# A change to a kernel

A Trainium2 kernel in Tile. Each change is traced through the code before it is run; then its result is given, and at the end why.

## The kernel

This version passes the check below. Parts that the changes do not touch are left out, as marked.

~~~python
from contextlib import ExitStack
import concourse.bass as bass
import concourse.tile as tile
from concourse import mybir
from concourse._compat import with_exitstack
from concourse.masks import make_identity
F32 = mybir.dt.float32
BF16 = mybir.dt.bfloat16
I32 = mybir.dt.int32
AF = mybir.ActivationFunctionType
ALU = mybir.AluOpType
AX = mybir.AxisListType
PSUM = bass.MemoryType.PSUM
DRAM = bass.MemoryType.DRAM
P = 128
# ... lines 16 to 36 left out
):
    nc = tc.nc
    N, D = x.shape
    (E,) = src.shape
    H, C = attn_l.shape
    KC = D // P
    WT = 2
    WN = WT * P
    NW = -(-N // WN)
    NT = NW * WT
    ET = -(-E // P)
    EG = -(-ET // P)
    U = -(-E // (NW * P)) + 2
    assert EG * P >= ET + U and N <= E and D == H * C
    DA = D + 2 * H
    const = ctx.enter_context(tc.tile_pool(name="const", bufs=1))
    work = ctx.enter_context(tc.tile_pool(name="work", bufs=2))
    psum = ctx.enter_context(tc.tile_pool(name="psum", bufs=2, space=PSUM))
    dram = ctx.enter_context(tc.tile_pool(name="dram", bufs=1, space=DRAM))
# ... lines 56 to 71 left out
    rows = const.tile([P, NT, D], F32, name="rows")
# ... lines 73 to 80 left out
    with tc.tile_pool(name="prep", bufs=1) as prep:
# ... lines 82 to 136 left out
        ends = prep.tile([P, EG, NW], F32, name="ends")
        nc.vector.scalar_tensor_tensor(ends, number, 1.0, may, op0=ALU.add, op1=ALU.mult)
# ... lines 139 to 154 left out
    with tc.tile_pool(name="deg", bufs=1) as deg:
# ... lines 156 to 167 left out
        count = psum.tile([P, NT], F32, name="po")
        B = 16
        for t0 in range(0, ET, B):
            n = min(B, ET - t0)
            hot_p = deg.tile([P, B, P], BF16, name="hot_p", bufs=2)
            hot_t = deg.tile([P, B, NT], BF16, name="hot_t", bufs=2)
# ... lines 174 to 180 left out
        root = deg.tile([P, NT], F32, name="root")
        nc.scalar.activation(root, count, AF.Sqrt, bias=1.0)
        nc.vector.reciprocal(dinv, root)
    def load_x(w, name):
        t = work.tile([P, WT, D], F32, name=name, bufs=3)
        n0, n1 = w * WN, min((w + 1) * WN, N)
# ... lines 187 to 221 left out
    def to_table(ht, w_sb, w, table):
        for c in range(WT):
            po = psum.tile([P, D], F32, name="po")
            times(ht, w_sb, c, po)
            t = w * WT + c
            nc.vector.tensor_scalar(rows[:, t, :], po, dinv[:, t:t + 1], None, op0=ALU.mult)
        nc.gpsimd.dma_start(table[w * WN:(w + 1) * WN, :].rearrange("(c p) d -> p c d", p=P),
                            rows[:, w * WT:(w + 1) * WT, :])
    def add_edges(table):
        with tc.tile_pool(name="edges", bufs=2) as ep:
            for w in range(NW):
# ... lines 233 to 237 left out
                with tc.For_i(first, end, U) as t:
                    to = ep.tile([P, U], F32, name="to")
                    nc.vector.tensor_scalar(to, dst_t[:, bass.ds(t, U)], float(-w * WN), None,
                                            op0=ALU.add)
                    frm = ep.tile([P, U], I32, name="frm")
                    nc.vector.tensor_copy(frm, src_t[:, bass.ds(t, U)])
                    acc = [psum.tile([P, D], F32, name=f"acc{c}", bufs=1) for c in range(WT)]
                    for j in range(U):
                        got = ep.tile([P, D], F32, name="got", bufs=16)
                        nc.gpsimd.indirect_dma_start(
                            out=got, out_offset=None, in_=table[:],
                            in_offset=bass.IndirectOffsetOnAxis(ap=frm[:, j:j + 1], axis=0))
                        hot = ep.tile([P, WN], F32, name="hot", bufs=4)
                        nc.vector.tensor_scalar(hot, iota_n, to[:, j:j + 1], None,
                                                op0=ALU.is_equal)
# ... lines 253 to 255 left out
                    for c in range(WT):
                        r = rows[:, w * WT + c, :]
                        nc.vector.tensor_add(r, r, acc[c])
    def received(w, bias):
        h = work.tile([P, WT, D], F32, name="h")
        for c in range(WT):
            t = w * WT + c
            nc.vector.scalar_tensor_tensor(h[:, c, :], rows[:, t, :], dinv[:, t:t + 1], bias,
                                           op0=ALU.mult, op1=ALU.add)
        return h
    for w in range(NW):
# ... lines 267 to 273 left out
        for m in range(KC):
            nc.scalar.activation(h1[:, m, :], pm[:, m, :], AF.Identity, bias=bp[:, m:m + 1])
# ... lines 276 to 278 left out
    wo = load_w(w_post, "wo")
    b2r = load_row(b2, "b2r")
    bor = load_row(b_post, "bor")
    wg = const.tile([P, KC, DA], F32, name="wg")
    nc.scalar.dma_start(wg[:, :, :D], w_gat.rearrange("(k p) n -> p k n", p=P))
    for i, a in enumerate((attn_l, attn_r)):
        ar = load_row(a.rearrange("h c -> (h c)"), f"attn{i}")
        for k in range(KC):
            prod = work.tile([P, H, C], F32, name="prod")
            nc.vector.tensor_mul(prod.rearrange("p h c -> p (h c)"), wg[:, k, :D], ar)
            nc.vector.tensor_reduce(wg[:, k, D + i * H:D + (i + 1) * H], prod, AX.X, ALU.add)
# ... lines 290 to 293 left out
    for w in range(NW):
        xb = load_x(w, "xt")
        for c in range(WT):
            nc.gpsimd.tensor_tensor(xb[:, c, :], xb[:, c, :], bor, ALU.add)
        ht = relu_turned(received(w, b2r))
        for c in range(WT):
            po = psum.tile([P, D], F32, name="po")
            times(ht, wo, c, po)
            nc.vector.tensor_add(rows[:, w * WT + c, :], po, xb[:, c, :])
        ht = relu_turned(normed(rows[:, w * WT:(w + 1) * WT, :]))
        got = work.tile([P, WT, DA], F32, name="xa")
        for c in range(WT):
            pm = psum.tile([P, DA], F32, name="pm")
            times(ht, wg, c, pm)
            nc.scalar.activation(got[:, c, :], pm, AF.Copy)
        nc.sync.dma_start(table3[w * WN:(w + 1) * WN, :].rearrange("(c p) d -> p c d", p=P), got)
    G = 7
    left = table3[:].rearrange("n (a h) -> (n a) h", h=H)
    with tc.tile_pool(name="att", bufs=2) as ap:
        for t0 in range(0, NT, G):
            g = min(G, NT - t0)
            xa = ap.tile([P, G, DA], F32, name="xg", bufs=3)
            al = ap.tile([P, G, H], F32, name="al", bufs=3)
            for j in range(g):
                nc.gpsimd.indirect_dma_start(
                    out=xa[:, j, :], out_offset=None, in_=table3[:],
                    in_offset=bass.IndirectOffsetOnAxis(ap=dst_i[:, t0 + j:t0 + j + 1], axis=0))
                nc.gpsimd.indirect_dma_start(
                    out=al[:, j, :], out_offset=None, in_=left,
                    in_offset=bass.IndirectOffsetOnAxis(ap=al_i[:, t0 + j:t0 + j + 1], axis=0))
            s = ap.tile([P, G, H], F32, name="s")
            nc.vector.tensor_add(s[:, :g, :], al[:, :g, :], xa[:, :g, D + H:])
            nc.vector.scalar_tensor_tensor(s[:, :g, :], s[:, :g, :], SLOPE, s[:, :g, :],
                                           op0=ALU.mult, op1=ALU.max)
            m = ap.tile([P, G], F32, name="m")
            nc.vector.tensor_reduce(m[:, :g], s[:, :g, :], AX.X, ALU.max)
            nc.vector.tensor_sub(s[:, :g, :], s[:, :g, :],
                                 m[:, :g, None].to_broadcast([P, g, H]))
            nc.scalar.activation(s[:, :g, :], s[:, :g, :], AF.Exp)
            nc.vector.tensor_reduce(m[:, :g], s[:, :g, :], AX.X, ALU.add)
            nc.vector.reciprocal(m[:, :g], m[:, :g])
            nc.vector.tensor_mul(s[:, :g, :], s[:, :g, :],
                                 m[:, :g, None].to_broadcast([P, g, H]))
            res = ap.tile([P, G, D], F32, name="res", bufs=3)
            for j in range(g):
                part = ap.tile([P, H, C], F32, name="part")
                nc.vector.tensor_mul(part, xa[:, j, :D].rearrange("p (h c) -> p h c", h=H),
                                     s[:, j, :, None].to_broadcast([P, H, C]))
                mix = ap.tile([P, C], F32, name="mix")
                nc.vector.tensor_reduce(mix, part.rearrange("p h c -> p c h"), AX.X, ALU.add)
                nc.vector.tensor_add(res[:, j, :].rearrange("p (h c) -> p h c", h=H),
                                     rows[:, t0 + j, :].rearrange("p (h c) -> p h c", h=H),
                                     mix[:, None, :].to_broadcast([P, H, C]))
            n0, n1 = t0 * P, min((t0 + g) * P, N)
            k, r = divmod(n1 - n0, P)
            if k:
                nc.sync.dma_start(out[n0:n0 + k * P, :].rearrange("(c p) d -> p c d", p=P),
                                  res[:, :k, :])
            if r:
                nc.sync.dma_start(out[n0 + k * P:n1, :], res[:r, k, :])
def fast_path(
# ... lines 355 to 358 left out
    src: bass.AP,
# ... lines 360 to 365 left out
    b2: bass.AP,
    w_post: bass.AP,
    b_post: bass.AP,
# ... lines 369 to 372 left out
):
    nc = tc.nc
    N, D = x.shape
    (E,) = src.shape
    H, C = attn_l.shape
    KC = D // P
    J = 14
    CE = J * P
    NCH = -(-E // CE)
    NT = -(-N // P)
    assert D == H * C
    M = 112
    LAG = 96
    OFF = 2 * LAG + P
    BW = OFF + P
    D1 = D + 4
    DA = D + 2 * H
    DR = D + H
    G = 7
    NG = NT // G
    assert NG * G == NT
    nj = [min(J, -(-(E - c * CE) // P)) for c in range(NCH)]
    complete = [min(max((M * c - LAG) // P, 0), NT) for c in range(NCH)] + [NT]
    assert NCH <= P and complete[NCH - 1] >= NT - 2
    const = ctx.enter_context(tc.tile_pool(name="fconst", bufs=1))
    dram = ctx.enter_context(tc.tile_pool(name="fdram", bufs=1, space=DRAM))
    table1 = dram.tile([NT * P, D1], F32, name="ftable1")
    table2 = dram.tile([NT * P, D], F32, name="ftable2")
    kept_x = dram.tile([NT * P, D], F32, name="kept_x")
    AC = -(-N // CE)
    XW = (M * (AC - 1) + OFF + P - 1) // P + 1
# ... lines 404 to 409 stand in the diff
    nc.gpsimd.iota(iota_w, pattern=[[1, P]], base=0, channel_multiplier=0,
                   allow_small_or_imprecise_dtypes=True)
    eps = const.tile([P, 1], F32, name="feps")
    nc.vector.memset(eps, EPS)
    warm = const.tile([P, 1], F32, name="warm")
    nc.scalar.activation(warm, eps, AF.Sqrt)
    src_t = const.tile([P, NCH, J], I32, name="fsrc_t")
    to_t = const.tile([P, NCH, J], F32, name="to_t")
    offs = const.tile([1, NCH], I32, name="offs")
    dinv = const.tile([P, NT], F32, name="fdinv")
    dinv2 = const.tile([P, NT], F32, name="fdinv2")
    root_t = const.tile([NT, P], F32, name="root_t")
    base_b = const.tile([P, NCH], F32, name="base_b")
    row_i = const.tile([P, AC], I32, name="row_i")
    keeps = const.tile([NCH, 2], F32, name="keeps")
    counted = const.tile([1, 1], F32, name="fcounted")
    lane = const.tile([P, 1], F32, name="lane")
    nc.gpsimd.iota(lane, pattern=[[0, 1]], base=0, channel_multiplier=1,
                   allow_small_or_imprecise_dtypes=True)
    wf = const.tile([P, KC, D], F32, name="wf")
    bb = const.tile([2, D], F32, name="bb")
    with tc.tile_pool(name="fprep", bufs=1) as prep:
# ... lines 432 to 437 left out
        CP = [c_of[k + 1] - c_of[k] for k in range(NPT)]
        Q = [n // L for n in CP]
        I = J * max(Q)
        BLOCK = 4 * max(CP)
        JB = [min(BLOCK // n, J) for n in CP]
        NA = NT * P // LB
        AW = [(n * M + NL) // LB + 2 for n in CP]
        AW = [n + n % 2 for n in AW]
        assert all(n % L == 0 for n in CP) and M % LB == 0 and max(AW) <= 256
        a_of = [max(M * c - LAG, 0) // LB for c in c_of[:-1]]
        w_of = [0] + [((M * c - LAG) // P) // G * G for c in c_of[1:-1]] + [NT]
        last = E - (NCH - 1) * CE
        def load_edges(e, pad, name):
            t = prep.tile([NCH, CE], I32, name=name)
            if last < CE:
                nc.vector.memset(t[:, last:], pad)
            some = (NCH - 1) // 16 * 16
            for c0, c1 in ((0, some), (some, NCH - 1)):
                nc.sync.dma_start(t[c0:c1, :],
                                  e[c0 * CE:c1 * CE].rearrange("(c e) -> c e", e=CE))
            nc.sync.dma_start(t[NCH - 1:NCH, :last], e[None, (NCH - 1) * CE:])
# ... lines 459 to 468 left out
        def load_x(g):
            n0, n1 = g * G * P, min((g + 1) * G * P, N)
            xt = prep.tile([P, G, D1], F32, name="fxt", bufs=XB)
            nc.gpsimd.memset(xt[:, :, D:], 0.0)
            k, r = divmod(n1 - n0, P)
            if k < G:
                nc.gpsimd.memset(xt[:, k:, :], 0.0)
            nc.sync.dma_start(xt[:, :k, :D],
                              x[n0:n0 + k * P, :].rearrange("(c p) d -> p c d", p=P))
            if r:
                nc.sync.dma_start(xt[:r, k, :D], x[n0 + k * P:n1, :])
            xs.append(xt)
        XB = 11
        for g in range(XB):
            load_x(g)
            if g == 1:
                src_r = load_edges(src, 0, "fsrc_r")
# ... lines 486 to 511 left out
        low_i = prep.tile([NCH, J], I32, name="low_i")
        nc.vector.tensor_scalar(low_i, dst_r.rearrange("c (j e) -> c j e", e=P)[:, :, 0],
                                ~(LB - 1), None, op0=ALU.bitwise_and)
        low = prep.tile([NCH, J], F32, name="low")
        nc.vector.tensor_copy(low, low_i)
        near = prep.tile([NCH, CE], F32, name="near_f")
        nc.vector.tensor_tensor(near.rearrange("c (j e) -> c j e", e=P),
                                dst_r.rearrange("c (j e) -> c j e", e=P),
                                low[:, :, None].to_broadcast([NCH, J, P]), ALU.subtract)
        by_kq = prep.tile([NCH, NPT, max(Q)], F32, name="by_kq")
        nc.vector.tensor_reduce(by_kq, perm, AX.X, ALU.add)
        by_kl = prep.tile([NCH, NPT, L], F32, name="by_kl")
        nc.vector.tensor_reduce(by_kl, perm.rearrange("c k q l -> c k l q"), AX.X, ALU.add)
        low_q = [prep.tile([NCH, J, q], F32, name=f"low_q{k}") for k, q in enumerate(Q)]
        for k, q in enumerate(Q):
            nc.gpsimd.tensor_mul(low_q[k], low[:, :, None].to_broadcast([NCH, J, q]),
                                 by_kq[:, k, None, :q].to_broadcast([NCH, J, q]))
        base = prep.tile([NCH, 1], F32, name="base")
        nc.vector.tensor_copy(base, dst_r[:, 0:1])
        to_f = prep.tile([NCH, CE], F32, name="fto_f")
        nc.vector.tensor_scalar(to_f, dst_r, base, None, op0=ALU.subtract)
        near_t = prep.tile([P, J, NCH], BF16, name="near_t")
        deg = prep.tile([P, NT], F32, name="fdeg")
        root = prep.tile([P, NT], F32, name="froot")
# ... lines 536 to 542 left out
        mean_i = prep.tile([NCH, 1], I32, name="mean_i")
# ... lines 544 to 547 left out
        nc.gpsimd.tensor_scalar(off, off, float(P * NT), None, op0=ALU.min)
# ... lines 549 to 552 left out
        nc.gpsimd.tensor_scalar(keeps[:, 1:2], keeps[:, 1:2], float(NL), float(P), op0=ALU.add,
                                op1=ALU.min)
        nc.gpsimd.tensor_scalar(ok[:, 0:1], off, 0.0, None, op0=ALU.is_ge)
        nc.gpsimd.tensor_scalar(ok[:, 1:2], off, float(OFF), None, op0=ALU.is_le)
        for i in range(2):
            nc.gpsimd.tensor_mul(keeps[:, 0:1], keeps[:, 0:1], ok[:, i:i + 1])
        nc.gpsimd.tensor_scalar(off, off, 0.0, float(OFF), op0=ALU.max, op1=ALU.min)
        with tc.tile_pool(name="wpsum", bufs=2, space=PSUM) as psum:
            wpt = prep.tile([P, KC, D], F32, name="wpt")
            for k in range(KC):
# ... lines 563 to 566 left out
                nc.scalar.activation(wpt[:, k, :], pt, AF.Copy)
            for i in range(KC):
# ... lines 569 to 572 left out
                nc.scalar.activation(wf[:, i, :], pw, AF.Copy)
# ... lines 574 to 577 left out
            nc.scalar.activation(bb[:1, :], pw[:1, :], AF.Copy)
        with tc.tile_pool(name="fpsum", bufs=2, space=PSUM) as psum, \
                tc.tile_pool(name="cpsum", bufs=1, space=PSUM) as cpsum:
# ... lines 581 to 585 left out
            def turned(rows, t, copy):
                for j0 in range(0, J, 4):
                    n = min(4, J - j0)
                    pt = psum.tile([P, 4, NCH], F32, name="ft")
                    for j in range(j0, j0 + n):
                        nc.tensor.transpose(pt[:, j - j0, :], rows[:, j * P:(j + 1) * P],
                                            ident[:NCH, :NCH])
                    copy(t[:, j0:j0 + n, :], pt[:, :n, :])
            def by_act(o, i):
                nc.scalar.activation(o, i, AF.Copy)
            turned(near, near_t, by_act)
            a_bf = prep.tile([I, NPT, L], BF16, name="a_bf")
            pa = psum.tile([I, NPT, L], F32, name="ft")
            for k, q in enumerate(Q):
                nc.tensor.matmul(pa[:J * q, k, :], low_q[k].rearrange("c j q -> c (j q)"),
                                 by_kl[:, k, :], start=True, stop=True)
                nc.scalar.activation(a_bf[:J * q, k, :], pa[:J * q, k, :], AF.Copy,
                                     scale=1.0 / LB, bias=-float(a_of[k]))
            turned(to_f, to_t.rearrange("p c j -> p j c"), by_act)
            src_f = prep.tile([NCH, CE], F32, name="fsrc_f")
            def turn_src():
                nc.scalar.activation(src_f, src_r, AF.Copy)
                turned(src_f, src_t.rearrange("p c j -> p j c"), by_act)
            parts = {}
            def count_block(k, j0):
                m = min(JB[k], J - j0)
                n, q_n, rows = CP[k], Q[k], J * Q[k]
                hot = prep.tile([P, R * BLOCK], BF16, name="hot_r", bufs=2)
                hot = hot[:, :R * m * n].rearrange("p (r j c) -> p r j c", j=m, c=n)
                near = near_t[:, None, j0:j0 + m, c_of[k]:c_of[k + 1]]
                nc.vector.tensor_tensor(
                    hot, near.to_broadcast([P, R, m, n]),
                    iota_r[:, :, :m * n].rearrange("p r (j c) -> p r j c", c=n), ALU.is_equal)
                if j0 == 0:
                    parts[k] = cpsum.tile([I, R, L], F32, name="tiles", bufs=2)[:rows]
                for j in range(m):
                    for q in range(q_n):
                        i = (j0 + j) * q_n + q
                        nc.tensor.matmul(parts[k], slide[:, I - 1 - i:I - 1 - i + rows],
                                         hot[:, :, j, q * L:(q + 1) * L], start=(i == 0),
                                         stop=(i == rows - 1))
            def place(k):
                rows, aw = J * Q[k], AW[k]
                tiles = prep.tile([I, R, L], BF16, name="tiles_b", bufs=2)[:rows]
                nc.scalar.activation(tiles, parts[k], AF.Copy)
                hot = prep.tile([I, L * max(AW)], BF16, name="hot_n", bufs=2)
                hot = hot[:rows, :L * aw].rearrange("i (l a) -> i l a", a=aw)
                nc.vector.tensor_tensor(hot, a_bf[:rows, k, :, None].to_broadcast([rows, L, aw]),
                                        iota_a[:rows, :, :aw], ALU.is_equal)
# ... lines 635 to 647 left out
                for r0, a0 in ((0, w0 * BQ), (R, w0 * BQ - 1)):
                    a, end = max(a0, 0), a0 + nw * BQ
                    while a < end:
                        i, o = divmod(a, 512)
# ... lines 652 to 659 left out
            def stats(g):
# ... lines 661 to 666 left out
                nc.scalar.activation(sc[:, w0:w0 + G], mv[:, w0:w0 + G, 1], AF.Sqrt, bias=eps)
            def norms(k):
                w0, w1 = w_of[k], w_of[k + 1]
                nc.vector.tensor_scalar(deg[:, w0:w1], parts[k][:, :w1 - w0], 1.0, None,
                                        op0=ALU.add)
                nc.scalar.activation(root[:, w0:w1], deg[:, w0:w1], AF.Sqrt)
                nc.vector.reciprocal(sc[:, w0:w1], sc[:, w0:w1])
                nc.vector.reciprocal(dinv[:, w0:w1], root[:, w0:w1])
                nc.vector.tensor_mul(sc[:, w0:w1], sc[:, w0:w1], dinv[:, w0:w1])
                nc.vector.scalar_tensor_tensor(nb[:, w0:w1], mv[:, w0:w1, 0], -1.0, sc[:, w0:w1],
                                               op0=ALU.mult, op1=ALU.mult)
                to_scale.extend(range(w0 // G, w1 // G))
            to_scale = []
            def scale(both):
                g = to_scale.pop(0)
                t = xs[g]
                nc.gpsimd.tensor_copy(t[:, :, D], dinv[:, g * G:(g + 1) * G])
                for i in range(G):
                    w = g * G + i
                    h = t[:, i, :D]
                    if both and i % 2:
                        nc.vector.tensor_scalar(h, h, sc[:, w:w + 1], nb[:, w:w + 1],
                                                op0=ALU.mult, op1=ALU.add)
                        nc.vector.tensor_scalar(h, h, 0.0, None, op0=ALU.max)
                    else:
                        nc.scalar.activation(h, h, AF.Relu, bias=nb[:, w:w + 1],
# ... lines 693 to 695 left out
                if g + XB < NG:
                    load_x(g + XB)
            stats(0)
            blocks = [(k, j0) for k in range(NPT) for j0 in range(0, J, JB[k])]
            for s, (k, j0) in enumerate(blocks):
                count_block(k, j0)
                if s + 1 < NG:
                    stats(s + 1)
                if j0 + JB[k] >= J:
                    place(k)
                if k and (j0 == JB[k] or JB[k] >= J):
# ... lines 707 to 716 left out
        psum = wpsum.enter_context(tc.tile_pool(name="kpsum", bufs=1, space=PSUM))
# ... lines 718 to 720 left out
        some = prep.tile([P, 1], F32, name="degs")
        nc.vector.tensor_reduce(some, deg, AX.X, ALU.add)
        nc.tensor.transpose(pk[:, 1, :], some, ident)
        nc.vector.tensor_reduce(counted, pk[:, 1, :], AX.X, ALU.add)
        nc.vector.tensor_scalar(counted, counted, float(E + NT * P), None, op0=ALU.is_equal)
        wide = prep.tile([NCH, P], F32, name="wide")
        nc.vector.tensor_copy(wide, base.to_broadcast([NCH, P]))
        pb = psum.tile([P, NCH], F32, name="fb")
        nc.tensor.matmul(pb, wide, ident[:NCH, :NCH], start=True, stop=True)
        nc.vector.tensor_copy(base_b, pb)
        nc.vector.tensor_scalar(row_i, base_b[:, :AC], lane, float(XW * P - 1), op0=ALU.add,
                                op1=ALU.min)
# ... lines 733 to 743 stand in the diff
        far = work.tile([P, 2, NCH], F32, name="far2", bufs=1)
        nc.vector.tensor_reduce(far[:, 0, :], to_t, AX.X, ALU.min)
        c, (n, r) = NCH - 1, divmod(last, P)
        nc.vector.tensor_reduce(far[:, 1, :c], to_t[:, :c, :], AX.X, ALU.max)
        nc.vector.tensor_reduce(far[:, 1, c:], to_t[:, c, None, :n], AX.X, ALU.max)
        if r:
            nc.vector.tensor_tensor(far[:r, 1, c:], far[:r, 1, c:], to_t[:r, c, n:n + 1], ALU.max)
        pt = psum.tile([P, KC + 1, P], F32, name="fpt", bufs=1)
        for i in range(2):
            nc.tensor.transpose(pt[:NCH, i, :], far[:, i, :], ident)
        ends = work.tile([NCH, 2], F32, name="far_ends", bufs=1)
        nc.vector.tensor_reduce(ends[:, 0:1], pt[:NCH, 0, :], AX.X, ALU.min)
        nc.vector.tensor_reduce(ends[:, 1:2], pt[:NCH, 1, :], AX.X, ALU.max)
        nc.vector.tensor_scalar(ends[:, 0:1], ends[:, 0:1], 0.0, None, op0=ALU.is_ge)
        nc.vector.tensor_tensor(ends[:, 1:2], ends[:, 1:2], keeps[:, 1:2], ALU.is_lt)
        nc.vector.tensor_mul(ends[:, 0:1], ends[:, 0:1], ends[:, 1:2])
        nc.vector.tensor_mul(ends[:, 0:1], ends[:, 0:1], keeps[:, 0:1])
        nc.tensor.transpose(pt[:1, 2, :NCH], ends[:, 0:1], ident[:NCH, :NCH])
        kept = work.tile([1, 1], F32, name="n_kept", bufs=1)
        nc.vector.tensor_reduce(kept, pt[:1, 2, :NCH], AX.X, ALU.add)
        nc.vector.tensor_add(kept, kept, counted)
        nc.vector.tensor_scalar(bad_row, kept, -1.0, float(NCH + 1), op0=ALU.mult, op1=ALU.add)
# ... lines 766 to 773 stand in the diff
            for k in range(KC):
                prod = work.tile([P, H, C], F32, name="fprod", bufs=1)
                nc.vector.tensor_mul(prod.rearrange("p h c -> p (h c)"), wg[:, k, :D], ar)
                nc.vector.tensor_reduce(wg[:, k, D + i * H:D + (i + 1) * H], prod, AX.X,
                                        ALU.add)
    def convolve(ep, table, stride, width, ahead, with_sum, psum, prepare, finish):
        state = {"w": 0, "n": 0}
        due, taken = [], {}
        new_rows = [max(min(P, NT * P - P * w - BW), 0) for w in range(NT)]
        def at(t, step, fills=None, then=None):
            d = {"t": t, "n": state["n"], "step": step, "fills": fills, "then": then}
            state["n"] += 1
            due.append(d)
            return d
        def do(d):
            if d in due:
                due.remove(d)
                if d["fills"]:
                    if taken.get(d["fills"]) is not None:
                        do(taken[d["fills"]])
                    taken[d["fills"]] = d["then"]
# ... lines 795 to 801 left out
        def new_buf():
            buf = work.tile([P, KC, BW], F32, name="buf", bufs=4)
            sbuf = work.tile([1, BW], F32, name="sbuf", bufs=4) if with_sum else None
            return buf, sbuf
        def load_rows(n0, n):
# ... lines 807 to 809 left out
            nc.sync.dma_start(s[:n, :], table[n0:n0 + n, :])
            return s
        def turn_sums(rows, i, v):
            for k in range(KC):
                nc.tensor.transpose(v["pt"][:, i * KC + k, :], rows[:, k * P:(k + 1) * P], ident)
            if with_sum:
                nc.tensor.transpose(v["ps"][:, i, :], rows[:, D:D + 1], ident)
        def new_turned(v):
            v["pt"] = psum.tile([P, 2 * KC, P], F32, name="fturn", bufs=1)
            if with_sum:
                v["ps"] = psum.tile([1, 2, P], F32, name="fsum", bufs=1)
        state["buf"] = new_buf()
        for n0 in range(0, BW, P):
            v, n = {}, min(P, BW - n0)
            new_turned(v)
            turn_sums(load_rows(n0, n), 0, v)
            nc.vector.tensor_copy(state["buf"][0][:, :, n0:n0 + n], v["pt"][:, :KC, :n])
            if with_sum:
                nc.vector.tensor_copy(state["buf"][1][:, n0:n0 + n], v["ps"][:, 0, :n])
        def ready(w):
            if w < NT:
# ... lines 831 to 838 stand in the diff
            nc.vector.tensor_tensor(h[:, :n, :], iota_p[:, None, :].to_broadcast([P, n, P]),
                                    to_t[:, c, :n, None].to_broadcast([P, n, P]), ALU.is_equal)
            return h
        def close(c, acc, t):
            sb = work.tile([P, width], F32, name="fsums", bufs=3)
            nc.scalar.activation(sb, acc, AF.Copy)
            v = {}
            near = c + 3 >= NCH
            def turn(_):
                new_turned(v)
                turn_sums(sb, 0, v)
                if complete[c + 1] > state["w"] and state["next"][1] is not None:
                    turn_sums(state["next"][1], 1, v)
            def add(now):
                buf, sbuf = state["buf"]
                off = nc.values_load(offs[0:1, c:c + 1], engines=(mybir.EngineType.DVE,),
                                     min_val=0, max_val=OFF,
                                     skip_runtime_bounds_check_because="clamped on the chip")
                b = buf[:, :, bass.ds(off, P)]
                nc.vector.tensor_add(b, b, v["pt"][:, :KC, :])
                if with_sum:
                    b = sbuf[:, bass.ds(off, P)]
                    nc.vector.tensor_add(b, b, v["ps"][:, 0, :])
                shift(now)
            def shift(now):
                w = state["w"]
                if w == complete[c + 1]:
# ... lines 866 to 872 stand in the diff
                    if rows is None:
                        nc.vector.memset(nxt[:, :, BW - P:], 0.0)
                    else:
                        nc.vector.tensor_copy(nxt[:, :, BW - P:], v["pt"][:, KC:, :])
                    if with_sum:
                        nc.vector.tensor_copy(nxs[:, :BW - P], sbuf[:, P:])
                        if rows is None:
                            nc.vector.memset(nxs[:, BW - P:], 0.0)
                        else:
                            nc.vector.tensor_copy(nxs[:, BW - P:], v["ps"][:, 1, :])
                    state["buf"] = nxt, nxs
                then = None
                for i, (o, step, fills) in reversed(list(enumerate(steps))):
                    then = at(now + (i + 1 if near else o), lambda _, step=step: step(), fills, then)
                state["w"] += 1
                ready(w + 1)
                if state["w"] < complete[c + 1]:
                    shift(now)
            at(t + (1 if c + 1 == NCH else 4 if near else 8), turn)
            at(t + (2 if c + 1 == NCH else 6 if near else 13), add)
        tiles = [(c, j) for c in range(NCH) for j in range(nj[c])]
        hots = {0: hot_of(0)}
        for t, (c, j) in enumerate(tiles):
            if j == 0:
                acc = psum.tile([P, width], F32, name="facc", bufs=2 if not with_sum else 3)
            if j == 0:
                gots = ep.tile([P, J, stride], F32, name="fgot", bufs=ahead)
            got = gots[:, j, :]
            nc.gpsimd.indirect_dma_start(
                out=got, out_offset=None, in_=table[:],
                in_offset=bass.IndirectOffsetOnAxis(ap=src_t[:, c, j:j + 1], axis=0))
# ... lines 904 to 911 left out
    def in_psum(psum, w, name, shape, other, other_shape, bufs=1):
        if w + 1 < NT:
            return psum.tile(shape, F32, name=name, bufs=1)
        return psum.tile(other_shape, F32, name=other, bufs=bufs)
    def fills(w, name):
        return name if w + 1 < NT else name + "_last"
    def prepare1(work, w):
        fs = work.tile([2, P], F32, name="fins", bufs=4)
        nc.sync.dma_start(fs[1:2, :], root_t[w:w + 1, :])
        return fs
    def finish1(work, psum, w, buf, sbuf, fs):
        nc.vector.tensor_copy(fs[:1, :], sbuf[:, :P])
        v = {}
        def d():
            po = v["po"] = in_psum(psum, w, "fpo", [P, D], "facc", [P, D + 1], 3)[:, :D]
            for k in range(KC):
                nc.tensor.matmul(po, buf[:, k, :P], wf[:, k, :], start=(k == 0), stop=False)
            nc.tensor.matmul(po, fs, bb, start=False, stop=True)
        def e():
            o = work.tile([P, D], F32, name="fo", bufs=3)
            nc.scalar.activation(o, v["po"], AF.Relu, scale=dinv2[:, w:w + 1])
            nc.scalar.dma_start(table2[w * P:(w + 1) * P, :], o)
            if w == 0:
                load_late(work)
                check_chunks(work, psum)
        return [(6, d, fills(w, "fpo")), (10, e, None)]
    with tc.tile_pool(name="psum1", bufs=1, space=PSUM) as psum, \
# ... lines 939 to 973 stand in the diff
                                           op0=ALU.mult, op1=ALU.add)
            nc.sync.dma_start(kept_x[w * P:(w + 1) * P, :], x2)
            st = work.tile([P, 6], F32, name="st2")
            nc.vector.bn_stats(st, x2)
            mv = v["mv"] = work.tile([P, 2], F32, name="mv2")
            nc.vector.bn_aggr(mv, st)
            v["sc"] = work.tile([P, 1], F32, name="sc2")
            nc.scalar.activation(v["sc"], mv[:, 1:2], AF.Sqrt, bias=eps)
        def h():
            nc.vector.reciprocal(v["sc"], v["sc"])
            v["nb"] = work.tile([P, 1], F32, name="nb2")
            nc.vector.scalar_tensor_tensor(v["nb"], v["mv"][:, 0:1], -1.0, v["sc"],
                                           op0=ALU.mult, op1=ALU.mult)
            v["h"] = work.tile([P, D], F32, name="h2")
            nc.scalar.activation(v["h"], v["x2"], AF.Relu, bias=v["nb"], scale=v["sc"])
        def i():
            pt = v["pt2"] = in_psum(psum, w, "fpt", [P, KC, P], "fturn", [P, 2 * KC, P])
            for k in range(KC):
                nc.tensor.transpose(pt[:, k, :], v["h"][:, k * P:(k + 1) * P], ident)
        def k():
            v["ht"] = work.tile([P, KC, P], F32, name="ht2")
# ... lines 995 to 1014 stand in the diff
        nc.sync.dma_start(to_all, dst[c * CE:(c + 1) * CE].partition_broadcast(P))
        return to_all
    def turn_hots(pool, c, to_all, bufs):
        hot_t[c] = pool.tile([P, CE], F32, name="hot_t", bufs=bufs)
        nc.vector.tensor_scalar(hot_t[c], to_all, base_b[:, c:c + 1], lane,
# ... lines 1020 to 1093 stand in the diff
                                  res[:, :k, :])
# ... lines 1095 to 1102 stand in the diff
                mix(g - 2)
def kernel_body(tc, *args):
    nc = tc.nc
    with tc.tile_pool(name="flag", bufs=1) as flag:
        bad = flag.tile([1, 1], I32, name="bad")
        with ExitStack() as ctx:
            with tc.manual_schedule():
                fast_path(ctx, tc, bad, *args)
        n_bad = nc.values_load(bad[0:1, 0:1], min_val=0, max_val=1 << 20,
                               skip_runtime_bounds_check_because="a count of chunks")
        with tc.If(n_bad > 0):
            with ExitStack() as ctx:
                general_path(ctx, tc, *args)
_INS = ['x', 'src', 'dst', 'L0_gnn_W_pre', 'L0_gnn_b_pre', 'L0_gnn_W1', 'L0_gnn_b1', 'L0_gnn_W2',
# ... lines 1117 to 1136 left out
~~~

## The check

Each version is built for the chip and then run in the instruction-level simulator with its race detector on. The run must end, and the outputs must be finite and agree with the reference within bounds. A version can fail by a data race, a semaphore race, a deadlock, NaN or inf, wrong values, a read of memory that it has not written, or a refusal by the build. The simulator fills memory that was never written with NaN and refuses most reads of bytes that still belong to an earlier tile. Tile gives a tile its slot at its first write; tiles of one tag take their slots in the order in which the code first writes them, while other ready work may be reordered; a deadlock over slots is found when the kernel is built.

## Change 1, to the kernel above

~~~diff
--- before.py
+++ after.py
@@ -404,6 +404,9 @@
     assert AC * J == NT and AC * CE <= E and XW < NT
     table_r = dram.tile([XW * P, DR], F32, name="table_r")
     table_l = dram.tile([NT * P, H], F32, name="table_l")
+    LW = 3
+    table_e = dram.tile([NT * P, H], F32, name="table_e")
+    roots = dram.tile([NT, P], F32, name="roots")
     ident = const.tile([P, P], F32, name="fident")
     make_identity(nc, ident)
     iota_w = const.tile([P, P], F32, name="iota_w")
@@ -733,11 +736,12 @@
         pr = psum.tile([NT, P], F32, name="fr")
         nc.tensor.transpose(pr, root, ident)
         nc.vector.tensor_copy(root_t, pr)
+        nc.sync.dma_start(roots, root_t)
         wpsum.close()
     wb = const.tile([P, KC, D], F32, name="fwb")
     wo = const.tile([P, KC, D], F32, name="fwo")
-    b2r = const.tile([1, D], F32, name="fb2r")
-    bor = const.tile([1, D], F32, name="fbor")
+    b2c = const.tile([P, KC], F32, name="fb2c")
+    bob = const.tile([P, D], F32, name="fbob")
     wg = const.tile([P, KC, DA], F32, name="fwg")
     def check_chunks(work, psum):
         last = E - (NCH - 1) * CE
@@ -766,8 +770,8 @@
     def load_late(work):
         for t, w in ((wb, w2), (wo, w_post), (wg[:, :, :D], w_gat)):
             nc.scalar.dma_start(t, w.rearrange("(k p) n -> p k n", p=P))
-        nc.scalar.dma_start(b2r, b2[None, :])
-        nc.scalar.dma_start(bor, b_post[None, :])
+        nc.scalar.dma_start(b2c, b2.rearrange("(k p) -> p k", p=P))
+        nc.scalar.dma_start(bob, b_post.partition_broadcast(P))
         for i, a in enumerate((attn_r, attn_l)):
             ar = work.tile([P, D], F32, name="far", bufs=1)
             nc.scalar.dma_start(ar, a.rearrange("h c -> (h c)").partition_broadcast(P))
@@ -831,8 +835,12 @@
                 n = new_rows[w]
                 state["next"] = prepare(w), load_rows(P * w + BW, n) if n else None
         ready(0)
-        iota_p = psum.tile([P, P], F32, name="iota_p", bufs=1)
+        const_p = psum.tile([P, P if with_sum else P + D], F32, name="iota_p", bufs=1)
+        iota_p = const_p[:, :P]
         nc.vector.tensor_copy(iota_p, iota_w)
+        if not with_sum:
+            state["bias"] = const_p[:, P:]
+            nc.vector.tensor_copy(state["bias"], bob)
         def hot_of(c):
             n = nj[c]
             h = ep.tile([P, J, P], F32, name="fhot", bufs=3)
@@ -866,7 +874,7 @@
                     return
                 buf, sbuf = state["buf"]
                 pre, rows = state["next"]
-                steps = finish(w, buf, sbuf, pre)
+                steps = finish(w, buf, sbuf, pre, state.get("bias"))
                 if w + 1 < NT:
                     nxt, nxs = new_buf()
                     nc.vector.tensor_copy(nxt[:, :, :BW - P], buf[:, :, P:])
@@ -939,35 +947,38 @@
             tc.tile_pool(name="edges1", bufs=1) as ep, \
             tc.tile_pool(name="fwork1", bufs=2) as work:
         convolve(ep, table1, D1, D + 1, 4, True, psum, lambda w: prepare1(work, w),
-                 lambda w, b, s, pre: finish1(work, psum, w, b, s, pre))
+                 lambda w, b, s, pre, _: finish1(work, psum, w, b, s, pre))
     def prepare2(work, w):
         n = min(P, N - w * P)
-        rm = work.tile([1, P], F32, name="rm", bufs=4)
-        nc.sync.dma_start(rm, root_t[w:w + 1, :])
-        xb = work.tile([P, D], F32, name="fxb", bufs=4)
+        rb = work.tile([P, P], F32, name="rb", bufs=4)
+        nc.sync.dma_start(rb, roots[w:w + 1, :].rearrange("a p -> (a p)").partition_broadcast(P))
+        xb = work.tile([P, D], F32, name="fxb", bufs=3)
         if n < P:
             nc.vector.memset(xb, 0.0)
         nc.sync.dma_start(xb[:n, :], x[w * P:w * P + n, :])
-        return rm, xb
-    def finish2(work, psum, w, buf, pre):
-        v = {"rm": pre[0], "x": pre[1]}
+        return rb, xb
+    def finish2(work, psum, w, buf, pre, bias):
+        v = {"root": pre[0], "x": pre[1]}
         def d():
             pz = in_psum(psum, w, "fpz", [P, D], "facc", [P, D], 2)
             pz = v["pz"] = pz.rearrange("p (k n) -> p k n", k=KC)
             for m in range(KC):
                 for k in range(KC):
                     nc.tensor.matmul(pz[:, m, :], wb[:, k, m * P:(m + 1) * P], buf[:, k, :P],
-                                     start=(k == 0), stop=False)
-                nc.tensor.matmul(pz[:, m, :], b2r[:, m * P:(m + 1) * P], v["rm"],
-                                 start=False, stop=True)
+                                     start=(k == 0), stop=(k == KC - 1))
         def e():
+            y = work.tile([P, KC, P], F32, name="fy", bufs=1)
+            for m in range(KC):
+                nc.vector.scalar_tensor_tensor(y[:, m, :], v["root"], b2c[:, m:m + 1],
+                                               v["pz"][:, m, :], op0=ALU.mult, op1=ALU.add)
             v["z"] = work.tile([P, KC, P], F32, name="fz", bufs=2)
-            nc.scalar.activation(v["z"], v["pz"], AF.Relu)
+            nc.scalar.activation(v["z"], y, AF.Relu)
+            nc.vector.tensor_add(v["x"], v["x"], bias)
         def f():
             po = v["po"] = in_psum(psum, w, "fpo", [P, D], "facc", [P, D], 2)
             for m in range(KC):
-                nc.tensor.matmul(po, v["z"][:, m, :], wo[:, m, :], start=(m == 0), stop=False)
-            nc.tensor.matmul(po, v["rm"], bor, start=False, stop=True)
+                nc.tensor.matmul(po, v["z"][:, m, :], wo[:, m, :], start=(m == 0),
+                                 stop=(m == KC - 1))
         def g():
             x2 = v["x2"] = work.tile([P, D], F32, name="fx2", bufs=3)
             nc.vector.scalar_tensor_tensor(x2, v["po"], dinv[:, w:w + 1], v["x"],
@@ -995,20 +1006,37 @@
             nc.scalar.activation(v["ht"], v["pt2"][:, :KC, :], AF.Copy)
         d0 = 0 if w < XW else DR
         def q():
-            px = in_psum(psum, w, "fpx", [P, DA], "iota_p", [P, P])
+            px = in_psum(psum, w, "fpx", [P, DA], "iota_p", [P, P + D])
             px = v["px"] = px[:, d0:] if w + 1 < NT else px[:, :H]
             for k in range(KC):
                 nc.tensor.matmul(px, v["ht"][:, k, :], wg[:, k, d0:],
                                  start=(k == 0), stop=(k == KC - 1))
         def r():
-            xa = work.tile([P, DA], F32, name="fxa")
+            if w < NT - LW:
+                xa = work.tile([P, DA], F32, name="fxa")
+            else:
+                xa = lates[w]
             nc.scalar.activation(xa[:, d0:], v["px"], AF.Copy)
             nc.scalar.dma_start(table_l[w * P:(w + 1) * P, :], xa[:, DR:])
+            if w < NT - LW:
+                nc.scalar.dma_start(table_e[w * P:(w + 1) * P, :], xa[:, DR:])
             if w < XW:
                 nc.scalar.dma_start(table_r[w * P:(w + 1) * P, :], xa[:, :DR])
-        return [(6, d, fills(w, "fpz")), (8, e, None), (12, f, fills(w, "fpo")), (14, g, None),
-                (16, h, None), (20, i, fills(w, "fpt")), (22, k, None),
-                (26, q, fills(w, "fpx")), (28, r, None)]
+        steps = [(6, d, fills(w, "fpz")), (8, e, None), (12, f, fills(w, "fpo")), (14, g, None),
+                 (16, h, None), (20, i, fills(w, "fpt")), (22, k, None),
+                 (26, q, fills(w, "fpx")), (28, r, None)]
+        t = w - FROM
+        if 0 <= t < J:
+            if t == 0:
+                own_rows(0)
+            def ends():
+                px = v["ends"] = in_psum(psum, w, "fpx", [P, DA], None, None)[:, :DR]
+                nc.tensor.matmul(px, hot_t[0][:, t * P:(t + 1) * P], rows[0], start=True,
+                                 stop=True)
+            def copied():
+                nc.scalar.activation(early[t // G][:, t % G, :], v["ends"], AF.Copy)
+            steps += [(32, ends, "fpx"), (34, copied, None)]
+        return steps
     hot_t = {}
     def load_ends(pool, c, bufs):
         to_all = pool.tile([P, CE], I32, name="to_all", bufs=bufs)
@@ -1020,74 +1048,115 @@
                                 op0=ALU.subtract, op1=ALU.is_equal)
     ap = ctx.enter_context(tc.tile_pool(name="fatt", bufs=2))
     rows = [ap.tile([P, DR], F32, name="rows", bufs=AC) for c in range(AC)]
-    EARLY = 3
+    EARLY = 2
+    FROM = 40
+    assert J % G == 0 and FROM > XW + 2 and FROM + J < NT - LW
+    lates = {w: ap.tile([P, DA], F32, name="fxl", bufs=LW) for w in range(NT - LW, NT)}
+    early = [ap.tile([P, G, DR], F32, name="fxe", bufs=J // G) for g in range(J // G)]
+    hot_l = [ap.tile([P, CE], F32, name="hot_l", bufs=LW) for i in range(LW)]
+    def own_rows(c):
+        nc.gpsimd.indirect_dma_start(
+            out=rows[c], out_offset=None, in_=table_r[:],
+            in_offset=bass.IndirectOffsetOnAxis(ap=row_i[:, c:c + 1], axis=0))
     with tc.tile_pool(name="psum2", bufs=1, space=PSUM) as psum, \
             tc.tile_pool(name="edges2", bufs=1) as ep, \
             tc.tile_pool(name="fwork2", bufs=2) as work:
         for c in range(EARLY):
             turn_hots(ap, c, load_ends(work, c, 1), EARLY)
+        none = work.tile([P, LW, H], F32, name="none", bufs=1)
+        nc.vector.memset(none, 0.0)
+        nc.sync.dma_start(table_e[(NT - LW) * P:, :].rearrange("(w p) h -> p w h", p=P), none)
+        from_all = work.tile([P, CE], I32, name="to_all", bufs=1)
+        nc.sync.dma_start(from_all, src[:CE].partition_broadcast(P))
+        for i in range(LW):
+            nc.vector.tensor_scalar(hot_l[i], from_all, float((NT - LW + i) * P), lane,
+                                    op0=ALU.subtract, op1=ALU.is_equal)
         convolve(ep, table2, D, D, 4, False, psum, lambda w: prepare2(work, w),
-                 lambda w, b, s, pre: finish2(work, psum, w, b, pre))
-        for c in range(AC):
-            nc.gpsimd.indirect_dma_start(
-                out=rows[c], out_offset=None, in_=table_r[:],
-                in_offset=bass.IndirectOffsetOnAxis(ap=row_i[:, c:c + 1], axis=0))
+                 lambda w, b, s, pre, bias: finish2(work, psum, w, b, pre, bias))
+        for c in range(1, AC):
+            own_rows(c)
     with tc.tile_pool(name="fmixes", bufs=2) as mp, \
             tc.tile_pool(name="apsum", bufs=1, space=PSUM) as psum:
-        late = {c: load_ends(mp, c, AC - EARLY) for c in range(EARLY, AC)}
+        late = {c: load_ends(mp, c, 3) for c in range(EARLY, EARLY + 3)}
+        def turn_late(c):
+            if c in late:
+                turn_hots(mp, c, late[c], 3)
+                if c + 3 < AC:
+                    late[c + 3] = load_ends(mp, c + 3, 3)
         ends, kept = {}, {}
+        groups = [(t, G) for t in range(0, NT - G, G)] + [(NT - G, 4), (NT - 3, 3)]
+        assert G == 7 and J % G == 0
         def keep(g):
+            t0, n = groups[g]
             kept[g] = mp.tile([P, G, D], F32, name="fxr", bufs=3)
-            nc.sync.dma_start(kept[g], kept_x[g * G * P:(g + 1) * G * P, :].rearrange(
+            nc.sync.dma_start(kept[g][:, :n, :], kept_x[t0 * P:(t0 + n) * P, :].rearrange(
                 "(c p) d -> p c d", p=P))
+        def missing(g):
+            px = psum.tile([P, G, H], F32, name="lacks", bufs=1)
+            for i in range(G):
+                t = groups[g][0] + i
+                for k in range(LW):
+                    nc.tensor.matmul(px[:, i, :], hot_l[k][:, t * P:(t + 1) * P],
+                                     lates[NT - LW + k][:, DR:], start=(k == 0),
+                                     stop=(k == LW - 1))
+            return px
         def ends_of(g):
+            t0, n = groups[g]
+            if t0 < J:
+                ends[g] = early[g]
+                if g + 1 == J // G:
+                    turn_late(1)
+                return
             xa = ends[g] = mp.tile([P, G, DR], F32, name="fxg", bufs=4)
-            for i in range(G):
-                c, j = divmod(g * G + i, J)
-                if j == 0 and c + 1 in late:
-                    turn_hots(mp, c + 1, late[c + 1], AC - EARLY)
-                px = psum.tile([P, DR], F32, name="fends", bufs=3)
+            for i in range(n):
+                c, j = divmod(t0 + i, J)
+                if j == 0:
+                    turn_late(c + 1)
+                px = psum.tile([P, DR], F32, name="fends", bufs=2)
                 nc.tensor.matmul(px, hot_t[c][:, j * P:(j + 1) * P], rows[c], start=True,
                                  stop=True)
                 nc.scalar.activation(xa[:, i, :], px, AF.Copy)
         def mix(g):
-            xa, xr, t0 = ends.pop(g), kept.pop(g), g * G
+            (t0, n), xa, xr = groups[g], ends.pop(g)[:, :groups[g][1], :], kept.pop(g)
+            xr = xr[:, :n, :]
             al = mp.tile([P, G, H], F32, name="fal", bufs=4)
-            for i in range(G):
+            for i in range(n):
                 c, j = divmod(t0 + i, J)
                 nc.gpsimd.indirect_dma_start(
-                    out=al[:, i, :], out_offset=None, in_=table_l[:],
+                    out=al[:, i, :], out_offset=None, in_=(table_l if c else table_e)[:],
                     in_offset=bass.IndirectOffsetOnAxis(ap=src_t[:, c, j:j + 1], axis=0))
-            s = mp.tile([P, G, H], F32, name="fs")
-            nc.vector.tensor_add(s, al, xa[:, :, D:])
+            s = mp.tile([P, G, H], F32, name="fs")[:, :n, :]
+            nc.vector.tensor_add(s, al[:, :n, :], xa[:, :, D:])
+            if t0 < J:
+                nc.vector.tensor_add(s, s, missing(g))
             nc.vector.scalar_tensor_tensor(s, s, SLOPE, s, op0=ALU.mult, op1=ALU.max)
-            m = mp.tile([P, G], F32, name="fm")
+            m = mp.tile([P, G], F32, name="fm")[:, :n]
             nc.vector.tensor_reduce(m, s, AX.X, ALU.max)
-            nc.vector.tensor_sub(s, s, m[:, :, None].to_broadcast([P, G, H]))
+            nc.vector.tensor_sub(s, s, m[:, :, None].to_broadcast([P, n, H]))
             nc.scalar.activation(s, s, AF.Exp)
             nc.vector.tensor_reduce(m, s, AX.X, ALU.add)
             nc.vector.reciprocal(m, m)
-            share = psum.tile([P, G, H], F32, name="share", bufs=1)
-            nc.vector.tensor_mul(share, s, m[:, :, None].to_broadcast([P, G, H]))
+            share = psum.tile([P, G, H], F32, name="share", bufs=1)[:, :n, :]
+            nc.vector.tensor_mul(share, s, m[:, :, None].to_broadcast([P, n, H]))
             xh = xa[:, :, :D].rearrange("p g (h c) -> p g h c", h=H)
             h2 = H // 2
-            near = mp.tile([P, h2, G, C], F32, name="near")
+            near = mp.tile([P, h2, G, C], F32, name="near")[:, :, :n, :]
             far = psum.tile([P, h2, 512], F32, name="far", bufs=1)
-            far = far[:, :, :G * C].rearrange("p h (g c) -> p h g c", c=C)
+            far = far[:, :, :n * C].rearrange("p h (g c) -> p h g c", c=C)
             for v, o in ((near, 0), (far, h2)):
                 nc.vector.tensor_mul(v.rearrange("p h g c -> p g h c"), xh[:, :, o:o + h2, :],
-                                     share[:, :, o:o + h2, None].to_broadcast([P, G, h2, C]))
-            some = mp.tile([P, G, C], F32, name="some")
+                                     share[:, :, o:o + h2, None].to_broadcast([P, n, h2, C]))
+            some = mp.tile([P, G, C], F32, name="some")[:, :n, :]
             nc.vector.tensor_add(some, near[:, 0], far[:, 0])
-            more = psum.tile([P, G, C], F32, name="more", bufs=1)
+            more = psum.tile([P, G, C], F32, name="more", bufs=1)[:, :n, :]
             nc.vector.tensor_add(more, near[:, 1], far[:, 1])
-            mixed = psum.tile([P, G, C], F32, name="fmix", bufs=1)
+            mixed = psum.tile([P, G, C], F32, name="fmix", bufs=1)[:, :n, :]
             nc.vector.tensor_add(mixed, some, more)
-            res = mp.tile([P, G, D], F32, name="fres", bufs=2)
+            res = mp.tile([P, G, D], F32, name="fres", bufs=2)[:, :n, :]
             nc.vector.tensor_add(res.rearrange("p g (h c) -> p g h c", h=H),
                                  xr.rearrange("p g (h c) -> p g h c", h=H),
-                                 mixed[:, :, None, :].to_broadcast([P, G, H, C]))
-            n0, n1 = t0 * P, min((t0 + G) * P, N)
+                                 mixed[:, :, None, :].to_broadcast([P, n, H, C]))
+            n0, n1 = t0 * P, min((t0 + n) * P, N)
             k, r = divmod(n1 - n0, P)
             if k:
                 nc.sync.dma_start(out[n0:n0 + k * P, :].rearrange("(c p) d -> p c d", p=P),
@@ -1095,8 +1164,8 @@
             if r:
                 nc.sync.dma_start(out[n0 + k * P:n1, :], res[:r, k, :])
         assert H == 4
-        for g in range(NG + 2):
-            if g < NG:
+        for g in range(len(groups) + 2):
+            if g < len(groups):
                 keep(g)
                 ends_of(g)
             if g >= 2:
~~~

### Trace

1. Hunks in order.
- 404: adds `LW = 3`, DRAM `table_e` [NT*P, H] and `roots` [NT, P].
- 733: DMA `root_t` to `roots`; `b2c` [P, KC] and `bob` [P, D] replace two [1, D] rows.
- 766: loads them.
- 831: `iota_p` PSUM tile widens to P + D in convolve 2 and holds `bob` as `state["bias"]`.
- 866: `finish` gets a fifth argument.
- 939: `rb` replaces `rm`, `fxb` 4 to 3 bufs, bias matmuls dropped, `fy` added.
- 995: `r` uses `lates` and `table_e`; windows 40..53 gain `ends` and `copied` on `fpx`.
- 1020: `EARLY` 2, `lates`, `early`, `hot_l`, `own_rows`; mixing over `groups`, `missing`, `lacks`; `fends` 3 to 2 bufs.

2. Numbers. `assert H == 4` and the 512-wide `far` with G*C columns suit C = 64, D = 256, KC = 2, DA = 264, DR = 260. NT is a multiple of 14, `FROM + J < NT - LW` asks NT > 57, and `complete[NCH-1] >= NT-2` binds E to N. N = 12500, E = 200000 satisfies all: NT = 98, AC = 7, NCH = 112, XW = (672+447)//128+1 = 9, 40 > 11, 54 < 95. These serve as a worked example; the real sizes are not printed.

3. Bias algebra. Before, `pz` gained b2[m*P+p]*root[n]. Now `y = root*b2c + pz`, with `rb` holding root[n] on every partition and `b2c[p,m]` = b2[m*P+p]: equal. Before, `po` gained root[n]*bor and was scaled by dinv, giving bor; now `v["x"]` gains `bias` directly. Both chains now close with `stop=(… == KC - 1)`. Operands: root in SBUF, pz in PSUM, one [P,1] scalar; x in SBUF, bias in PSUM. The Trainium skill's PSUM page allows VectorE at most one PSUM tensor input, and each instruction has one.

4. Who writes first? `bob` and `b2c` are written in `load_late`, traced in `e` of window 0 in convolve 1; their first reads are in convolve 2. `roots` is written before `wpsum.close()`, and `prepare2` reads it later through a DRAM tile. The strided `b2c` load is 256 single-element descriptors, far from 65,535. Whether the builder wants a flag for it is not shown.

5. PSUM in convolve 2: `fturn` 1, `facc` 2, `iota_p` 384*4 = 1536 B 1, `fpz`, `fpo`, `fpt`, `fpx` 4: eight banks. Final phase: `lacks` 1, `fends` 2, `share` 1, `far` 2, `more` 1, `fmix` 1: eight.

6. Does the last window's reuse of tag `iota_p` overwrite a live bias? `q(97)` takes a new tile there with shape [P, P+D]. Bias readers are the `e` steps; near the end the steps run at now+i+1, so `e(97)` is at +2 and `q(97)` at +8, and q depends on e's data through x2, h and ht. No bias read follows.

7. `fxb` with 3 slots. `xb(w+3)` is first written in `ready` at shift(w+2); `xb(w)` is last read in `g(w)`. Middle: shifts are at least 14 ticks apart, g at +14, prepare of w+3 at +28 or later. End: let T be the close of chunk 108. Shift at T+13 has g at T+27. Chunk 109 is near: shift T+20, g T+24. Chunk 110: shift T+34, writing the slot freed at T+27. Last chunk (9 tiles): T+42+9+2 = T+53, two shifts; the prepare in the first needs the tile read at T+24. Three live tiles at most, so no slot cycle. `fy`, bufs=1, is written and consumed inside one `e`.

8. `fpx` sharing. For w = 40: q +26, r +28, ends +32, copied +34. The next window's q is at +40 or later, and `do` forces `taken["fpx"]` before each fill, so a fill always follows the preceding drain. `in_psum(..., None, None)` is reached only for w ≤ 53, where w+1 < NT.

9. Is `table_r` complete at `own_rows(0)`? It is traced in finish2 for w = 40. `r(8)` comes 28 ticks after shift 8, about two windows later. `row_i` is clamped to XW*P-1 = 1151, and windows 0..8 write rows 0..1151 in all DR columns. `hot_t[0]` is built before the convolve. `early[0]`, `early[1]` receive t = 0..13, all 14 columns of [P, DR].

10. `table_e` and `missing`. Windows 0..94 write it, `none` zeroes rows 95*P onward, so no NaN row. For chunk 0, `hot_l[k][p, e]` is 1 where src[e] = (95+k)*P+p. The matmul gives out[edge, h] = `lates` left value, else 0. `src_t[p,0,j]` is src[j*P+p], the same order as column t*P+p. `r(95..97)` writes `xa[:, 260:]`, exactly the slice `missing` reads; columns 0..259 stay unwritten but unread. Seven groups share a bank, each finished before the next `start`; the PSUM page says first_mm clears bits, not data, so earlier sums survive.

11. Groups: t0 = 0..84 by 7 (13), then (91,4), (95,3): 98 windows. Both groups with t0 < 14 have n = 7, matching `lacks`. Last: n0 = 12160, n1 = 12500, k = 2, r = 84, within res's 3. Group (91,4) gives k = 4, r = 0. `keep` reads only n windows.

12. Late hots: loads for 2, 3, 4; chunk 1's first window turns 2 and loads 5 into its freed slot; then 6. `turn_late(1)` finds nothing, since `hot_t[1]` comes from EARLY = 2. Three slots hold c and c+1. `to_all` with one buf in fwork2 is turned before each reload.

13. Space, convolve 2, per partition at 32 B padding. Const: 1088 + 12544 (src_t, to_t) + 448 + 832 + 512 + 448 + 128 + 3072 + 4096 + 1056 + 2112 = 26336, flag 32. `fatt`: rows 7280 + hot_t 14336 + hot_l 21504 + fxl 3168 + fxe 14560 = 60848. edges2: fhot 21504 + fgot 57344 = 78848. fwork2 without the table-row tile: buf 14336, fsums 3072, rb 2048, fxb 3072, fy 1024, fz 2048, fx2 3072, h2 2048, ht2 2048, fxa 2112, to_all 7168, none 64, small 256 = 42368. Sum 208432. The limit is about 208 KiB, leaving about 4,560: four 1 KiB row buffers fit with about 464 left, five do not. That buffer count is in omitted lines. Final phase: 26368 + 60848 + mp 119616 = 206832, fits.

14. Weighing: no printed line shows a race, slot cycle, unwritten read or wrong sum. The tightest points are the SBUF total and the widened `iota_p`. The riskiest new access is `missing` reading `lates`, closed by `nc.scalar.activation(xa[:, d0:], v["px"], AF.Copy)`, which writes the same columns. A pass is forecast; a refusal for space is the main alternative.

Verdict before the run: it passes the check (chance of passing: 80 in 100).

### Result

The version passed the check. It also gave the right result on a Trainium2 chip.

## Why change 1 passed

A near version was refused by the build:

~~~text
ValueError: Not enough space for pool "fwork2" with 47.375 kb per partition, max_allocated=0 in MemoryType.SB. There was 38.53125 kb per partition left
  Pool allocated at kernel.py:1063
  line 1198, in kernel: kernel_body(tc, *args)
  line 1170, in kernel_body: with tc.tile_pool(name="flag", bufs=1) as flag:
~~~

From that version to this one:

~~~diff
--- before.py
+++ after.py
@@ -953,5 +953,5 @@
         rb = work.tile([P, P], F32, name="rb", bufs=4)
         nc.sync.dma_start(rb, roots[w:w + 1, :].rearrange("a p -> (a p)").partition_broadcast(P))
-        xb = work.tile([P, D], F32, name="fxb", bufs=4)
+        xb = work.tile([P, D], F32, name="fxb", bufs=3)
         if n < P:
             nc.vector.memset(xb, 0.0)
@@ -968,5 +968,5 @@
                                      start=(k == 0), stop=(k == KC - 1))
         def e():
-            y = work.tile([P, KC, P], F32, name="fy", bufs=2)
+            y = work.tile([P, KC, P], F32, name="fy", bufs=1)
             for m in range(KC):
                 nc.vector.scalar_tensor_tensor(y[:, m, :], v["root"], b2c[:, m:m + 1],
@@ -1049,5 +1049,5 @@
     ap = ctx.enter_context(tc.tile_pool(name="fatt", bufs=2))
     rows = [ap.tile([P, DR], F32, name="rows", bufs=AC) for c in range(AC)]
-    EARLY = 3
+    EARLY = 2
     FROM = 40
     assert J % G == 0 and FROM > XW + 2 and FROM + J < NT - LW
@@ -1078,5 +1078,10 @@
     with tc.tile_pool(name="fmixes", bufs=2) as mp, \
             tc.tile_pool(name="apsum", bufs=1, space=PSUM) as psum:
-        late = {c: load_ends(mp, c, AC - EARLY) for c in range(EARLY, AC)}
+        late = {c: load_ends(mp, c, 3) for c in range(EARLY, EARLY + 3)}
+        def turn_late(c):
+            if c in late:
+                turn_hots(mp, c, late[c], 3)
+                if c + 3 < AC:
+                    late[c + 3] = load_ends(mp, c + 3, 3)
         ends, kept = {}, {}
         groups = [(t, G) for t in range(0, NT - G, G)] + [(NT - G, 4), (NT - 3, 3)]
@@ -1100,12 +1105,12 @@
             if t0 < J:
                 ends[g] = early[g]
-                if g + 1 == J // G and 1 in late:
-                    turn_hots(mp, 1, late[1], AC - EARLY)
+                if g + 1 == J // G:
+                    turn_late(1)
                 return
             xa = ends[g] = mp.tile([P, G, DR], F32, name="fxg", bufs=4)
             for i in range(n):
                 c, j = divmod(t0 + i, J)
-                if j == 0 and c + 1 in late:
-                    turn_hots(mp, c + 1, late[c + 1], AC - EARLY)
+                if j == 0:
+                    turn_late(c + 1)
                 px = psum.tile([P, DR], F32, name="fends", bufs=2)
                 nc.tensor.matmul(px, hot_t[c][:, j * P:(j + 1) * P], rows[c], start=True,
~~~

The tightest place is SBUF in the second convolution. The near version's message gives `fwork2` 47.375 KiB wanted and 38.53125 KiB left, so it was 8.84375 KiB short.

Three edited lines close that gap:
- `name="fxb", bufs=3` and `name="fy", bufs=1` each drop a 1 KiB buffer at D = 256, so the pool falls to 45.375 KiB.
- `EARLY = 2` drops one `[P, CE]` F32 `hot_t` tile, 1792 * 4 = 7168 B, from `fatt`, which is open before `fwork2`. That raises the room to 45.53125 KiB.

The margin is 0.15625 KiB, or 160 B. The deciding rule is the builder's space check, taken from the message. A third `hot_t`, a fourth `fxb` or a second `fy` would each exceed the margin.

Moving one chunk out of `EARLY` enlarges the late set. `late = {c: load_ends(mp, c, 3) ...}` with `turn_late` rotates three slots per tag. The old `AC - EARLY` would now want five of each, about 28 KiB more in `fmixes`, beyond the roughly 6 KiB left there (that variant was not run).

The smaller buffering does not close a slot cycle: `fy` is consumed inside one `e`, and the window that takes an `fxb` slot comes after `g` of the window three before.

The trace in hindsight. The forecast was right; step 13 decided it, leaning on the left-out row-buffer count. Its four-buffer case, 42368 + 4096 = 46464 B, equals the 45.375 KiB that the message's 47.375 KiB leaves once the two dropped buffers are taken off, which settles that doubt.

False steps:
- 13, "464 left": the message gives 160. Its "rows 7280" and "fxe 14560" are unpadded; at 32 B padding they are 7392 and 14592, 144 B more. The other 160 B are not explained by printed lines.
- 7, "T+42+9+2 = T+53": chunk 111 has 9 tiles and closes at T+28+9, so its shift is at T+39. That is still after T+24, so the slot conclusion stands.

To carry over. When a change adds persistent tiles to a nearly full SBUF, add up in padded bytes every pool open at once, and after lowering a prefetch count recheck the later pool that takes over the displaced tiles.
